# A change to a kernel

A Trainium2 kernel in Tile for eight cores. Each change is traced through the code before it is run; then its result is given, and at the end why.

## The inputs

From the reference program:

~~~python
kernel_name = 'mk_hybrid_d1_jaxref_r8_1bcb6a'
~~~

The reference program's inputs, by name, type and shape, before any split over the cores:

~~~text
L0_attn_a_hidden_states: bfloat16 [4, 512, 256]
L0_attn_a_Wq: bfloat16 [256, 256]
L0_attn_a_bq: bfloat16 [256]
L0_attn_a_Wk: bfloat16 [256, 256]
L0_attn_a_bk: bfloat16 [256]
L0_attn_a_Wv: bfloat16 [256, 256]
L0_attn_a_bv: bfloat16 [256]
L0_attn_a_Wo: bfloat16 [256, 256]
L0_attn_a_bo: bfloat16 [256]
L0_attn_a_latent_keys: bfloat16 [64, 256]
L0_attn_b_Wq: bfloat16 [256, 256]
L0_attn_b_Wk: bfloat16 [256, 256]
L0_attn_b_Wv: bfloat16 [256, 256]
L0_attn_b_Wo: bfloat16 [256, 256]
L0_attn_b_Wg1: bfloat16 [8, 256]
L0_attn_b_Wg2: bfloat16 [256, 8]
L0_attn_b_o_norm_weight: bfloat16 [8]
L0_ffn_Wsh_up: bfloat16 [2, 256, 128]
L0_ffn_Wsh_down: bfloat16 [2, 128, 256]
L0_ffn_Wrt_up: bfloat16 [16, 256, 128]
L0_ffn_Wrt_down: bfloat16 [16, 128, 256]
L0_ffn_W_router: bfloat16 [256, 16]
~~~

## The kernel

This version passes the check below.

~~~python
import math
import numpy as np
import ml_dtypes
import concourse.bass as bass
from concourse import mybir
from concourse.replica_groups import get_cc_xor_peer_info
F32 = mybir.dt.float32
BF16 = mybir.dt.bfloat16
F16 = mybir.dt.float16
ALU = mybir.AluOpType
ACTF = mybir.ActivationFunctionType
AX = mybir.AxisListType
BIG = 1e30
MASK16 = 60000.0
SAFE = 28.0
N_EXP = 16
PTW = 768
OFF_A, OFF_B = 64, 576
Q_LO = (0, 64, 128, 192)
def input_shard_spec():
    return {"L0_attn_a_hidden_states": (("core_a", "core_b"), None, None)}
def _parity_tables():
    inv = 1.0 / 10000.0 ** (np.arange(0, 8, 2, dtype=np.float32) / np.float32(8))
    fut = np.zeros((2, 128, 2, 128), np.float32)
    rot = np.zeros((2, 128, 6, 16), np.float32)
    r = np.arange(128)
    def cs(chunk):
        pos = (chunk * 32 + r % 32).astype(np.float32)
        f = pos[:, None] * inv[None, :].astype(np.float32)
        c, s = np.cos(f), np.sin(f)
        return np.concatenate([c, c, -s, s], 1)
    for p in range(2):
        for t in range(2):
            chunk = 2 * (4 * t + r // 32) + p
            rot[p, :, t] = cs(chunk) * np.float32(1.0 / math.sqrt(8))
            for n in range(16):
                b, w = n // 4, n % 4
                kc = 2 * (2 * b + w % 2) + (p if w < 2 else 1 - p)
                fut[p, n, t] = np.where(kc == chunk, BIG, np.where(kc > chunk, -BIG, 0.0))
        for b in range(4):
            w = r // 32
            rot[p, :, 2 + b] = cs(2 * (2 * b + w % 2) + np.where(w < 2, p, 1 - p))
    return fut.reshape(2, 128, 256).astype(ml_dtypes.bfloat16), rot.reshape(2, 128, 96).astype(np.float16)
def _const_tables():
    r = np.arange(128)
    ident = np.eye(128, dtype=np.float32)
    tri = np.where(np.arange(64)[None, :] >= (r % 64)[:, None], 3.0e38, 0.0)
    ind = (r[:, None] // 32 == np.arange(4)[None, :]) / 32.0
    m8 = (r[:, None] // 16 == np.arange(8)[None, :]) * 1.0
    m16 = (r[:, None] // 8 == np.arange(16)[None, :]) * 1.0
    kc = np.zeros((128, 4, 24), np.float32)
    for b in range(4):
        kc[r, b, 4 * b + r // 32] = -MASK16
        kc[:, b, 16] = 256.0
    e0 = np.zeros((128, 128), np.float32)
    e0[0] = 1.0
    rsc = np.where((r % 32 >= 8) & (r % 32 < 24), MASK16, 1.0).astype(np.float32)[:, None]
    t16 = np.concatenate([ident, ind, kc.reshape(128, 96), e0], 1).astype(np.float16)
    pick = (r[:, None] == (np.arange(256) % 16)[None, :]) * 1.0
    tb = np.concatenate([ident, tri, m8, m16, pick], 1).astype(ml_dtypes.bfloat16)
    causal = np.zeros((128, 2, 512), np.float32)
    for t in range(2):
        for q in range(128):
            i = 4 * t + q // 32
            c0 = 128 * (i // 2) + 32 * (i % 2)
            causal[q, t, c0 + q % 32 + 1:c0 + 32] = -BIG
    return t16, tb, rsc, causal.astype(ml_dtypes.bfloat16)
def kernel(tc, ins, outs):
    from contextlib import ExitStack
    nc = tc.nc
    with ExitStack() as es:
        _body(tc, nc, ins, outs[0], es)
def _body(tc, nc, ins, out, es):
    V, S, G, T = nc.vector, nc.scalar, nc.gpsimd, nc.tensor
    W = {k.replace("L0_", ""): v for k, v in ins.items()}
    cpool = es.enter_context(tc.sbuf_pool(name="const", bufs=1))
    wpool = es.enter_context(tc.sbuf_pool(name="work", bufs=2))
    spool = es.enter_context(tc.sbuf_pool(name="small", bufs=4))
    mpool = es.enter_context(tc.sbuf_pool(name="mid", bufs=4))
    psum = es.enter_context(tc.psum_pool(name="psum", bufs=6))
    pacc = es.enter_context(tc.psum_pool(name="pacc", bufs=1))
    ET = mybir.EngineType
    def ct(shape, dt=BF16, name=None):
        return cpool.tile(shape, dt, name=name)
    def ps(shape, dt=F32, name="ps"):
        return psum.tile(shape, dt, tag="ps", name=name)
    prep_n = [0]
    def ps2(shape, dt=F32, name="psp"):
        prep_n[0] ^= 1
        return pacc.tile(shape, dt, tag=f"acc{prep_n[0]}", name=name)
    xown = ct([128, 2, 256], F16, name="xown")
    xpar = ct([128, 2, 256], F16, name="xpar")
    xkv = ct([128, 2, 4, 2, 64], F16, name="xkv")
    gath = [nc.dram_tensor(f"gathered{t}", [4, 256, 256], BF16) for t in range(2)]
    gview = [g.rearrange("b (i q s) d -> b q i s d", i=4, q=2, s=32) for g in gath]
    rank = nc.sync.snap(nc.sync.partition_id())
    par = nc.sync.snap(rank % 2)
    xin = ct([128, 2, 256], name="xin")
    xsrc = W["attn_a_hidden_states"][0].rearrange("(t i q s) d -> q t i s d", t=2, i=4, q=2, s=32)
    for t in range(2):
        nc.sync.dma_start(
            out=xin[:, t, :],
            in_=xsrc[bass.ds(par, 1), t].rearrange("q i s d -> (q i) s d"),
        )
    t16_np, tb_np, rsc_np, causal_np = _const_tables()
    fut_np, rot_np = _parity_tables()
    tb_d = nc.inline_tensor(tb_np, name="const_bf16")
    t16_d = nc.inline_tensor(t16_np, name="const_f16")
    rsc_d = nc.inline_tensor(rsc_np, name="const_f32")
    fut_d = nc.inline_tensor(fut_np, name="future_tables")
    rot_d = nc.inline_tensor(rot_np, name="rope_tables")
    tb = ct([128, tb_np.shape[1]], name="tb")
    t16 = ct([128, t16_np.shape[1]], F16, name="t16")
    rsc = ct([128, 1], F32, name="rsc")
    fut = ct([128, 2, 128], name="fut")
    rot = ct([128, 96], F16, name="rot")
    lat = ct([64, 256], name="lat")
    ident, tri, m8, m16, pick = tb[:, 0:128], tb[:, 128:192], tb[:, 192:200], tb[:, 200:216], tb[:, 216:472]
    ident16, ind = t16[:, 0:128], t16[:, 128:132]
    kconst = t16[:, 132:228].rearrange("p (b c) -> p b c", b=4)
    e0 = t16[:, 228:356]
    def load2(name, eng):
        t = ct([128, 2, 256], name="w_" + name)
        eng.dma_start(out=t[:], in_=W[name].rearrange("(t p) f -> p t f", p=128))
        return t
    nc.scalar.dma_start(out=tb[:], in_=tb_d[:])
    nc.scalar.dma_start(out=lat[:], in_=W["attn_a_latent_keys"][:, :])
    wq_a = load2("attn_a_Wq", nc.scalar)
    wo_a = load2("attn_a_Wo", nc.scalar)
    nc.sync.dma_start(out=t16[:], in_=t16_d[:])
    bqv = ct([128, 2, 2], name="bqv")
    nc.sync.dma_start(out=bqv[:, 0, :], in_=W["attn_a_bq"].rearrange("(t p) -> p t", p=128))
    wv_a = load2("attn_a_Wv", nc.sync)
    nc.sync.dma_start(out=bqv[:, 1, :], in_=W["attn_a_bv"].rearrange("(t p) -> p t", p=128))
    bo = ct([1, 256], name="bo")
    nc.sync.dma_start(out=bo[:], in_=W["attn_a_bo"].rearrange("(o f) -> o f", o=1))
    wr = ct([128, 2, 16], name="wr")
    nc.sync.dma_start(out=wr[:], in_=W["ffn_W_router"].rearrange("(p k) e -> p k e", k=2))
    wup = ct([128, 18, 2, 128], name="wup")
    wdn = ct([128, 18, 256], name="wdn")
    nc.sync.dma_start(out=wup[:, 0:2], in_=W["ffn_Wsh_up"].rearrange("e (p k) d -> p e k d", k=2))
    nc.sync.dma_start(out=wdn[:, 0:2], in_=W["ffn_Wsh_down"].rearrange("e p h -> p e h"))
    wq_b = load2("attn_b_Wq", nc.sync)
    wk_b = load2("attn_b_Wk", nc.sync)
    wv_b = load2("attn_b_Wv", nc.sync)
    wo_b = load2("attn_b_Wo", nc.sync)
    wg1 = ct([8, 256], name="wg1")
    nc.sync.dma_start(out=wg1[:], in_=W["attn_b_Wg1"][:, :])
    wg2 = ct([128, 2, 8], name="wg2")
    nc.sync.dma_start(out=wg2[:], in_=W["attn_b_Wg2"].rearrange("(t p) r -> p t r", p=128))
    for q in range(2):
        sl = slice(8 * q, 8 * q + 8)
        nc.sync.dma_start(out=wup[:, 2 + 8 * q:10 + 8 * q], in_=W["ffn_Wrt_up"][sl].rearrange("e (p k) d -> p e k d", k=2))
        nc.sync.dma_start(out=wdn[:, 2 + 8 * q:10 + 8 * q], in_=W["ffn_Wrt_down"][sl].rearrange("e p h -> p e h"))
    nc.sync.dma_start(out=rsc[:], in_=rsc_d[:])
    nc.sync.dma_start(out=fut[:], in_=fut_d[bass.ds(par, 1)].rearrange("q p (t c) -> (q p) t c", t=2))
    nc.sync.dma_start(out=rot[:], in_=rot_d[bass.ds(par, 1)].rearrange("q p f -> (q p) f"))
    causal_d = nc.inline_tensor(causal_np, name="causal_table")
    causal = ct([128, 2, 512], name="causal")
    nc.sync.dma_start(out=causal[:], in_=causal_d[:])
    onorm = ct([128, 8], name="onorm")
    nc.sync.dma_start(out=onorm[:], in_=W["attn_b_o_norm_weight"][:].partition_broadcast(128))
    cc = es.enter_context(tc.collective(replica_groups=[list(range(8))], shared_outs=[xpar[:], gath[0][:], gath[1][:]], sems=3))
    es.enter_context(tc.manual_schedule(engines={ET.PE, ET.Activation, ET.DVE, ET.Pool}))
    mhalf = ct([128, 16], F32, name="mhalf")
    V.memset(mhalf[:], -0.5)
    rows = ct([128, 256], F16, name="rows")
    V.memset(rows[:], 0.0)
    gpad = ct([128, 2, 128], F16, name="gpad")
    V.memset(gpad[:], 0.0)
    Vt = ct([128, 4, 32, 9], name="Vt")
    V.memset(Vt[:, :, :, 8:9], 1.0)
    dummy = ct([128, 1], F32, name="dummy")
    Qt = ct([128, 2, 32, 32], F16, name="Qt")
    Kt = ct([128, 4, 32, 32], F16, name="Kt")
    PT = ct([128, 32, PTW], name="PT")
    G.memset(Qt[:], 0.0)
    def key_consts(bs):
        for b in bs:
            G.tensor_copy(out=Kt[:, b, :, 8:32], in_=kconst[:, b].unsqueeze(1).to_broadcast([128, 32, 24]))
    def kslice(ap, k):
        return ap.rearrange("p (c k) -> p k c", k=2)[:, k]
    def tcols(t):
        return slice(t * 128, (t + 1) * 128)
    class LN:
        def __init__(self, src, t):
            self.src, self.t = src[:, t], t
        def bn(self):
            st = spool.tile([128, 6], F32, name="st")
            self.mv = spool.tile([128, 2], F32, name="mv")
            V.bn_stats(out=st[:], in_=self.src)
            self.st = st
        def fin(self):
            V.bn_aggr(out=self.mv[:], in_=self.st[:])
            self.rs = spool.tile([128, 1], F32, name="rs")
            V.tensor_scalar(out=self.rs[:], in0=self.mv[:, 1:2], scalar1=1e-5, scalar2=None, op0=ALU.add)
            G.tensor_tensor(out=self.rs[:], in0=self.rs[:], in1=mhalf[:, 0:1], op=ALU.pow)
        def stats(self):
            self.bn()
            self.fin()
        def norm(self):
            self.xn = wpool.tile([128, 256], F16, name="xn")
            V.tensor_scalar(
                out=self.xn[:], in0=self.src, scalar1=self.mv[:, 0:1], scalar2=self.rs[:], op0=ALU.subtract, op1=ALU.mult
            )
        def transpose(self):
            self.px = ps([128, 2, 128], F16)
            for k in range(2):
                T.transpose(self.px[:, k], kslice(self.xn[:], k), ident16)
        def put(self, dst):
            self.transpose()
            V.tensor_copy(out=dst, in_=self.px[:])
        def rest(self, dst):
            self.norm()
            self.put(dst)
    S.activation(dummy[:], mhalf[:, 0:1], ACTF.Exp)
    pt = ps([128, 2, 64], BF16)
    for j in range(2):
        T.transpose(pt[:, j], lat[:, j * 128:(j + 1) * 128], ident[0:64, 0:64])
    latT = ct([128, 2, 64], name="latT")
    V.tensor_copy(out=latT[:], in_=pt[:])
    latbd = ct([128, 2, 8, 64], name="latbd")
    for j in range(2):
        (V, G)[j].tensor_tensor(
            out=latbd[:, j],
            in0=latT[:, j].unsqueeze(1).to_broadcast([128, 8, 64]),
            in1=m8.unsqueeze(2).to_broadcast([128, 8, 64]),
            op=ALU.mult,
        )
    x1 = ct([128, 2, 256], F32, name="x1")
    xnT = ct([128, 2, 256], F16, name="xnT1")
    ln = [LN(xin, t) for t in range(2)]
    ln[0].stats()
    G.memset(PT[:, :, 0:64], 0.0)
    amat = ct([128, 2, 1024], F16, name="amat")
    for j in range(2):
        for k in range(2):
            pa = ps([128, 512])
            T.matmul(pa[:], lhsT=kslice(wq_a[:, j], k), rhs=latbd[:, j], start=True, stop=True)
            S.activation(amat[:, k, j * 512:(j + 1) * 512], pa[:], ACTF.Copy, scale=0.25)
    def transpose_w(w, strided, alloc=ps2):
        pw = alloc([128, 2, 256], BF16)
        for a in range(2):
            for o in range(2):
                src = kslice(w[:, o], a) if strided else w[:, o, a * 128:(a + 1) * 128]
                T.transpose(pw[:, a, o * 128:(o + 1) * 128], src, ident)
        return pw
    pwo = transpose_w(wo_a, False)
    woTa = ct([128, 2, 256], name="woTa")
    S.copy(out=woTa[:], in_=pwo[:])
    bqb = ct([128, 2, 128], name="bqb")
    V.tensor_scalar(
        out=bqb[:], in0=bqv[:, 0, :].unsqueeze(2).to_broadcast([128, 2, 128]), scalar1=0.25, scalar2=None, op0=ALU.mult
    )
    ln[0].rest(xnT[:, :, tcols(0)])
    ln[1].stats()
    G.memset(PT[:, :, 512:576], 0.0)
    ln[1].norm()
    w01 = [ct([128, 16, 64], F16, name=f"w01_{t}") for t in range(2)]
    exs = [ct([128, 16, 64], F16, name=f"ex_{t}") for t in range(2)]
    units = [(t, hh) for t in range(2) for hh in range(2)]
    pls, v8s, d4s, rcs = {}, {}, {}, {}
    def logits(t, hh):
        pl = pls[t, hh] = ps([128, 8, 64])
        for k in range(2):
            T.matmul(pl[:], lhsT=xnT[:, k, tcols(t)], rhs=amat[:, k, hh * 512:(hh + 1) * 512], start=(k == 0), stop=False)
        T.matmul(pl[:], lhsT=bqb[:, hh], rhs=latbd[:, hh], start=False, stop=True)
    def maxes(t, hh):
        pl = pls[t, hh]
        v8 = v8s[t, hh] = ct([128, 8, 8], F32, name=f"v8_{t}{hh}")
        for h in range(8):
            V.max(out=v8[:, h], in_=pl[:, h])
        nm = d4s[t, hh, 0] = ct([128, 8], F32, name=f"nm_{t}{hh}")
        V.tensor_scalar(out=nm[:], in0=v8[:, :, 0], scalar1=-1.0, scalar2=None, op0=ALU.mult)
        d4 = d4s[t, hh] = ct([128, 8, 4], F32, name=f"d4_{t}{hh}")
        V.tensor_tensor(out=d4[:], in0=v8[:, :, 0:4], in1=v8[:, :, 0:1].to_broadcast([128, 8, 4]), op=ALU.subtract)
    def exps(t, hh):
        d4, nm = d4s[t, hh], d4s[t, hh, 0]
        S.activation(d4[:], d4[:], ACTF.Exp)
        for h in range(8):
            S.activation(exs[t][:, hh * 8 + h], pls[t, hh][:, h], ACTF.Exp, bias=nm[:, h:h + 1])
    def mask(t, hh):
        hsl = slice(hh * 8, hh * 8 + 8)
        V.tensor_tensor(
            out=w01[t][:, hsl], in0=pls[t, hh][:], in1=v8s[t, hh][:, :, 3:4].to_broadcast([128, 8, 64]), op=ALU.is_ge
        )
        s4 = spool.tile([128, 8], F32, name="s4")
        rc = spool.tile([128, 8], F16, name="rc")
        V.tensor_reduce(out=s4[:], in_=d4s[t, hh][:], axis=AX.X, op=ALU.add)
        with nc.allow_low_precision("softmax weights are kept in fp16"):
            V.reciprocal(out=rc[:], in_=s4[:])
        G.tensor_tensor(
            out=w01[t][:, hsl], in0=w01[t][:, hsl], in1=rc[:].unsqueeze(2).to_broadcast([128, 8, 64]), op=ALU.mult
        )
    def weigh(t, hh):
        hsl = slice(hh * 8, hh * 8 + 8)
        V.tensor_tensor(out=exs[t][:, hsl], in0=exs[t][:, hsl], in1=w01[t][:, hsl], op=ALU.mult)
    wTs = [ct([128, 8, 128], F16, name=f"wT{t}") for t in range(2)]
    def wtrans(t, q):
        pq = ps([128, 4, 128], F16)
        for u in range(4):
            T.transpose(pq[:, u], exs[t][:, (4 * q + u) * 2:(4 * q + u) * 2 + 2, :], ident16)
        return pq
    def wcopy(t, q, pq):
        (S.copy if q == 0 else V.tensor_copy)(out=wTs[t][:, 4 * q:4 * q + 4], in_=pq[:])
    bmat = ct([128, 8, 256], F16, name="bmat")
    cmat = ct([128, 2, 256], F16, name="cmat")
    pos = {}
    def attn_out(t, q):
        if q == 0:
            pos[t] = ps([128, 256])
            for k in range(2):
                T.matmul(pos[t][:], lhsT=xnT[:, k, tcols(t)], rhs=cmat[:, k], start=(k == 0), stop=False)
            T.matmul(pos[t][:], lhsT=e0, rhs=rows[:], start=False, stop=False)
        for kt in range(4 * q, 4 * q + 4):
            T.matmul(pos[t][:], lhsT=wTs[t][:, kt], rhs=bmat[:, kt], start=False, stop=(kt == 7))
        if q:
            V.tensor_tensor(out=x1[:, t], in0=pos[t][:], in1=xin[:, t], op=ALU.add)
    def bpart(kk):
        pb = ps2([128, 2, 256])
        for u in range(2):
            kt = 2 * kk + u
            T.matmul(
                pb[:, u], lhsT=latbd[:, kt // 4, (kt % 4) * 2:(kt % 4) * 2 + 2, :], rhs=woTa[:, kt // 4],
                start=True, stop=True,
            )
        S.copy(out=bmat[:, 2 * kk:2 * kk + 2], in_=pb[:])
    wqg = ct([128, 2, 512], name="wqg")
    wkv = ct([128, 2, 512], name="wkv")
    woTb = ct([128, 2, 256], name="woTb")
    wg2T = ct([8, 256], name="wg2T")
    def prep(w, strided, dst, alloc=ps2):
        pw = transpose_w(w, strided, alloc)
        S.copy(out=dst, in_=pw[:])
    def gate_weights():
        pg = ps([8, 256], BF16)
        for o in range(2):
            T.transpose(pg[:, o * 128:(o + 1) * 128], wg2[:, o], ident)
        S.copy(out=wg2T[:], in_=pg[:])
        pg2 = ps([128, 2, 256])
        for k in range(2):
            T.matmul(pg2[:, k], lhsT=kslice(wg1[:], k), rhs=wg2T[:], start=True, stop=True)
        S.copy(out=wqg[:, :, 256:512], in_=pg2[:])
    def warm(n):
        if n:
            pw = ps([128, 512], name="warm")
            for _ in range(n):
                T.matmul(pw[:, 0:256], lhsT=ident, rhs=wup[:, 2], start=True, stop=True)
    logits(0, 0)
    ln[1].transpose()
    bpart(0)
    bpart(1)
    logits(0, 1)
    maxes(0, 0)
    exps(0, 0)
    V.tensor_copy(out=xnT[:, :, tcols(1)], in_=ln[1].px[:])
    bpart(2)
    bpart(3)
    logits(1, 0)
    maxes(0, 1)
    exps(0, 1)
    logits(1, 1)
    pcm = ps2([128, 2, 256])
    for k in range(2):
        for j in range(2):
            T.matmul(pcm[:, k], lhsT=kslice(wv_a[:, j], k), rhs=woTa[:, j], start=(j == 0), stop=(j == 1))
    S.copy(out=cmat[:], in_=pcm[:])
    pbr = ps2([1, 256])
    for j in range(2):
        T.matmul(pbr[:], lhsT=bqv[:, 1, j:j + 1], rhs=woTa[:, j], start=(j == 0), stop=(j == 1))
    mask(0, 0)
    maxes(1, 0)
    exps(1, 0)
    mask(0, 1)
    key_consts((0, 1))
    weigh(0, 0)
    pq = wtrans(0, 0)
    wcopy(0, 0, pq)
    maxes(1, 1)
    exps(1, 1)
    S.activation(dummy[:], exs[1][:, 15, 0:1], ACTF.Gelu)
    V.tensor_tensor(out=rows[0:1], in0=pbr[:], in1=bo[:], op=ALU.add)
    weigh(0, 1)
    pq = wtrans(0, 1)
    mask(1, 0)
    wcopy(0, 1, pq)
    attn_out(0, 0)
    mask(1, 1)
    key_consts((2, 3))
    weigh(1, 0)
    attn_out(0, 1)
    pq = wtrans(1, 0)
    wcopy(1, 0, pq)
    prep(wq_b, True, wqg[:, :, 0:256])
    ln = [LN(x1, t) for t in range(2)]
    weigh(1, 1)
    pq = wtrans(1, 1)
    wcopy(1, 1, pq)
    ln[0].stats()
    prep(wk_b, True, wkv[:, :, 0:256])
    attn_out(1, 0)
    attn_out(1, 1)
    flag = ct([1, 1], mybir.dt.int32, name="flag")
    bound = {}
    def gram():
        pgr = bound["p"] = ps([128, 4, 128])
        for i in range(4):
            w = (wqg, wkv)[i // 2][:, :, 128 * (i % 2):128 * (i % 2) + 128]
            for k in range(2):
                T.matmul(pgr[:, i], lhsT=w[:, k], rhs=w[:, k], start=(k == 0), stop=(k == 1))
    def row_sums():
        mag = wpool.tile([128, 4, 128], BF16, name="mag")
        S.activation(mag[:], bound["p"][:], ACTF.Abs)
        prs = ps([128, 4, 16])
        for i in range(4):
            T.matmul(prs[:, i], lhsT=mag[:, i], rhs=m16, start=True, stop=True)
        bound["s"] = prs
    def decide():
        prs = bound["s"]
        mx = bound["m"] = spool.tile([128, 2], BF16, name="rowmax")
        V.tensor_reduce(out=mx[:], in_=prs[:].rearrange("p (w f) h -> p w (f h)", w=2), axis=AX.X, op=ALU.max)
        pt_ = ps([1, 2, 128], BF16, name="pbound")
        for i in range(2):
            T.transpose(pt_[:, i], bound["m"][:, i:i + 1], ident)
        top = spool.tile([1, 2], F32, name="top")
        V.tensor_reduce(out=top[:], in_=pt_[:], axis=AX.X, op=ALU.max)
        V.tensor_tensor(out=top[:, 0:1], in0=top[:, 0:1], in1=top[:, 1:2], op=ALU.mult)
        V.tensor_scalar(out=flag[:], in0=top[:, 0:1], scalar1=(SAFE * math.sqrt(8) / 256) ** 2, scalar2=None, op0=ALU.is_gt)
    def ffn(src, ln, emit, nw):
        xT = wpool.tile([128, 2, 256], F16, name="xT")
        gT = wpool.tile([128, 256], F16, name="gT")
        pr = ps([128, 2, 16], name="pr")
        r8 = spool.tile([128, 2, 8], F32, name="r8")
        th = spool.tile([128, 2, 16], F32, name="th")
        ln[1].bn()
        ln[0].norm()
        ln[1].fin()
        warm(nw[0])
        ln[0].put(xT[:, :, tcols(0)])
        warm(nw[3])
        for k in range(2):
            T.matmul(pr[:, 0], lhsT=xT[:, k, tcols(0)], rhs=wr[:, k], start=(k == 0), stop=(k == 1))
        warm(nw[1])
        ln[1].rest(xT[:, :, tcols(1)])
        warm(nw[2])
        for k in range(2):
            T.matmul(pr[:, 1], lhsT=xT[:, k, tcols(1)], rhs=wr[:, k], start=(k == 0), stop=(k == 1))
        mids = [None] * 9
        def up(i):
            pu = ps([128, 2, 256])
            for u in range(2):
                for k in range(2):
                    T.matmul(pu[:, u], lhsT=wup[:, 2 * i + u, k], rhs=xT[:, k], start=(k == 0), stop=(k == 1))
            mids[i] = cpool.tile([128, 2, 256], BF16, tag=f"mid_{i}", name=f"mid_{i}")
            S.activation(mids[i][:], pu[:], ACTF.Gelu)
        gates = {}
        def spread(i):
            gates[i] = mpool.tile([128, 2, 256], F16, name="gb")
            for u in range(2):
                V.stream_shuffle(out=gates[i][:, u].bitcast(F32), in_=gT[:].bitcast(F32), mask=[2 * i + u - 2] * 32)
        def weight(i, eng):
            eng.tensor_tensor(out=mids[i][:], in0=mids[i][:], in1=gates[i][:], op=ALU.mult)
        def down(i, t):
            for u in range(2):
                e = 2 * i + u
                T.matmul(acc[t][:], lhsT=mids[i][:, u, tcols(t)], rhs=wdn[:, e], start=(e == 0), stop=(e == 17))
        for t in range(2):
            V.max(out=r8[:, t], in_=pr[:, t])
        V.tensor_tensor(out=th[:], in0=pr[:], in1=r8[:, :, 0:1].to_broadcast([128, 2, 16]), op=ALU.subtract)
        S.activation(th[:], th[:], ACTF.Tanh, scale=0.5)
        top2 = spool.tile([128, 2, 16], F32, name="top2")
        re = spool.tile([128, 2, 16], F32, name="re")
        rsum = spool.tile([128, 2], F32, name="rsum")
        V.tensor_tensor(out=top2[:], in0=pr[:], in1=r8[:, :, 1:2].to_broadcast([128, 2, 16]), op=ALU.is_ge)
        V.tensor_scalar(out=re[:], in0=th[:], scalar1=-1.0, scalar2=1.0, op0=ALU.mult, op1=ALU.add)
        V.reciprocal(out=re[:], in_=re[:])
        V.scalar_tensor_tensor(out=re[:], in0=th[:], scalar=1.0, in1=re[:], op0=ALU.add, op1=ALU.mult)
        V.tensor_reduce(out=rsum[:], in_=re[:], axis=AX.X, op=ALU.add)
        V.tensor_tensor(out=top2[:], in0=top2[:], in1=re[:], op=ALU.mult)
        V.reciprocal(out=rsum[:], in_=rsum[:])
        V.tensor_tensor(
            out=gpad[:].rearrange("p t (q c) -> p t q c", q=4)[:, :, :, 0:16],
            in0=top2[:].unsqueeze(2).to_broadcast([128, 2, 4, 16]),
            in1=rsum[:].unsqueeze(2).unsqueeze(3).to_broadcast([128, 2, 4, 16]), op=ALU.mult,
        )
        acc = [pacc.tile([128, 256], F32, tag=f"acc{t}", name=f"acc{t}") for t in range(2)]
        for i in range(5):
            up(i)
        pg = ps([128, 256], F16)
        for t in range(2):
            T.transpose(pg[:, tcols(t)], gpad[:, t], ident16)
        V.tensor_copy(out=gT[:], in_=pg[:])
        for i in range(5, 9):
            up(i)
        for i in (1, 3, 5, 7):
            spread(i)
            spread(i + 1)
            weight(i, V)
            weight(i + 1, G if i < 5 else V)
        order = [(i, t) for i in range(4) for t in range(2)]
        order += [(4, 0), (5, 0), (6, 0), (4, 1), (7, 0), (8, 0)]
        order += [(i, 1) for i in range(5, 9)]
        for i, t in order:
            down(i, t)
            if (i, t) == (8, 0):
                emit(0, acc[0])
        emit(1, acc[1])
    x2 = ct([128, 2, 256], F32, name="x2")
    ln3 = []
    def emit1(t, a):
        V.tensor_tensor(out=x2[:, t], in0=a[:], in1=x1[:, t], op=ALU.add)
        ln3.append(LN(x2, t))
        ln3[t].bn()
        if t:
            ln3[0].norm()
        ln3[t].fin()
    ffn(x1, ln, emit1, nw=(2, 4, 3, 2))
    gram()
    gate_weights()
    prep(wv_b, True, wkv[:, :, 256:512], ps)
    for t in range(2):
        ln3[t].transpose()
        px = ln3[t].px
        if not t:
            ln3[1].norm()
        V.tensor_copy(out=xown[:, :, tcols(t)], in_=px[:])
        S.copy(out=xkv[:, :, 2 * t:2 * t + 2, 0], in_=px[:].rearrange("p k (b s) -> p k b s", b=2))
    row_sums()
    decide()
    prep(wo_b, False, woTb[:], ps)
    inc0 = 16
    for arm in tc.SwitchCoreId([mybir.EngineType.Pool], n=256):
        peer = get_cc_xor_peer_info(arm.logical, 1, node_id_4=arm.node_id_4)
        inc0 = bin(peer.peer_dma_mask).count("1")
        cc.remote_dma(
            xpar[:].rearrange("p k t -> p (k t)"), xown[:].rearrange("p k t -> p (k t)"),
            remote_sem=cc.sems[0], pid=peer.peer_pid, routing_id=peer.peer_routing_id, dma_engine_mask=peer.peer_dma_mask,
        )
    cc.wait_inc(cc.sems[0], inc0, acquire=[xpar[:]])
    qc = ct([128, 2, 256], F16, name="qc")
    kc = ct([128, 4, 256], F16, name="kc")
    sig = ct([128, 2, 256], F32, name="sig")
    def rope(pq, i, dst, cmp):
        raw = wpool.tile([128, 2, 32, 8], F16, name="raw")
        S.copy(out=raw[:].rearrange("p i h d -> p (i h d)"), in_=pq.rearrange("p i c -> p (i c)"))
        a = wpool.tile([128, 2, 32, 8], F16, name="ra")
        b = wpool.tile([128, 2, 32, 8], F16, name="rb")
        cs = rot[:, 16 * i:16 * i + 32].rearrange("p (i c) -> p i c", i=2)
        def tab(lo, hi):
            return cs[:, :, lo:hi].unsqueeze(2).to_broadcast([128, 2, 32, hi - lo])
        cv = cmp.rearrange("p i (h d) -> p i h d", d=8)
        V.tensor_tensor(out=a[:], in0=raw[:], in1=tab(0, 8), op=ALU.mult)
        V.tensor_tensor(out=b[:, :, :, 0:4], in0=raw[:, :, :, 4:8], in1=tab(8, 12), op=ALU.mult)
        V.tensor_tensor(out=b[:, :, :, 4:8], in0=raw[:, :, :, 0:4], in1=tab(12, 16), op=ALU.mult)
        V.tensor_tensor(out=cv, in0=a[:], in1=b[:], op=ALU.add)
        G.tensor_copy(out=dst, in_=cv)
    def project(src, w):
        pp = ps([128, 2, 256], name="pp")
        for i in range(2):
            for k in range(2):
                T.matmul(pp[:, i], lhsT=src(k, i), rhs=w(k), start=(k == 0), stop=(k == 1))
        return pp
    qTc = ct([128, 2, 256], F16, name="qTc")
    pq = project(lambda k, i: xown[:, k, tcols(i)], lambda k: wqg[:, k, 0:256])
    rope(pq[:], 0, Qt[:, :, :, 0:8], qc[:])
    pgg = project(lambda k, i: xown[:, k, tcols(i)], lambda k: wqg[:, k, 256:512])
    S.activation(sig[:], pgg[:], ACTF.Tanh, scale=0.5)
    S.activation(dummy[:], sig[:, 1, 0:1], ACTF.Exp)
    unsafe = nc.values_load(flag[0:1, 0:1], engines=(ET.PE, ET.DVE), min_val=0, max_val=1)
    V.tensor_copy(out=xkv[:, :, :, 1], in_=xpar[:].rearrange("p k (b s) -> p k b s", b=4))
    raws = []
    for b in (0, 2):
        pk = project(lambda k, i: xkv[:, k, b + i], lambda k: wkv[:, k, 0:256])
        raw = wpool.tile([128, 2, 32, 8], F16, name="rawk")
        S.copy(out=raw[:].rearrange("p i h d -> p (i h d)"), in_=pk[:].rearrange("p i c -> p (i c)"))
        raws.append(raw)
    pqc = ps([128, 2, 256], F16)
    for t in range(2):
        for f in range(2):
            T.transpose(pqc[:, f, tcols(t)], qc[:, t, 128 * f:128 * f + 128], ident16)
    S.copy(out=qTc[:], in_=pqc[:])
    def vproj(b):
        pv_ = project(lambda k, i: xkv[:, k, b + i], lambda k: wkv[:, k, 256:512])
        S.copy(out=Vt[:, b:b + 2, :, 0:8], in_=pv_[:].rearrange("p i (h d) -> p i h d", d=8))
    vproj(0)
    pkm = pacc.tile([128, 2, 16], F32, tag="acc0", name="pkm")
    kbd = ct([128, 2, 16, 16], F16, name="kbd")
    pgts = [None, None]
    def rope_k(j, f):
        hs = slice(16 * f, 16 * f + 16)
        raw = raws[j]
        a = wpool.tile([128, 2, 16, 8], F16, name="ka")
        b = wpool.tile([128, 2, 16, 8], F16, name="kb")
        cs = rot[:, 32 + 32 * j:64 + 32 * j].rearrange("p (i c) -> p i c", i=2)
        def tab(lo, hi):
            return cs[:, :, lo:hi].unsqueeze(2).to_broadcast([128, 2, 16, hi - lo])
        V.tensor_tensor(out=a[:], in0=raw[:, :, hs], in1=tab(0, 8), op=ALU.mult)
        V.tensor_tensor(out=b[:, :, :, 0:4], in0=raw[:, :, hs, 4:8], in1=tab(8, 12), op=ALU.mult)
        V.tensor_tensor(out=b[:, :, :, 4:8], in0=raw[:, :, hs, 0:4], in1=tab(12, 16), op=ALU.mult)
        cv = kc[:, 2 * j:2 * j + 2, 128 * f:128 * f + 128].rearrange("p i (h d) -> p i h d", d=8)
        V.tensor_tensor(out=cv, in0=a[:], in1=b[:], op=ALU.add)
        G.tensor_copy(out=Kt[:, 2 * j:2 * j + 2, hs, 0:8], in_=cv)
    def kmean(f):
        for b in range(4):
            T.matmul(pkm[:, f, 4 * b:4 * b + 4], lhsT=kc[:, b, 128 * f:128 * f + 128], rhs=ind, start=True, stop=True)
    def block_diag(f):
        V.tensor_tensor(
            out=kbd[:, f], in0=pkm[:, f].unsqueeze(1).to_broadcast([128, 16, 16]),
            in1=m16.unsqueeze(2).to_broadcast([128, 16, 16]), op=ALU.mult,
        )
    def gate_future(f):
        if f:
            pgts[f] = pacc.tile([128, 2, 16, 16], F32, tag="acc1", name="pgt1")
        else:
            pgts[f] = ps([128, 2, 16, 16], name="pgt")
        for t in range(2):
            T.matmul(pgts[f][:, t], lhsT=fut[:, t], rhs=pick, start=(t == 0), stop=False)
    def gate_scores(f):
        for t in range(2):
            T.matmul(pgts[f][:, t], lhsT=qTc[:, f, tcols(t)], rhs=kbd[:, f], start=False, stop=(t == 1))
    KT = ct([128, 8, 512], F16, name="KT")
    QT = ct([128, 8, 256], F16, name="QT")
    g8 = ct([128, 2, 32, 8], F32, name="g8")
    thr = ct([128, 2, 32], F32, name="thr")
    gts = ct([128, 2, 16, 16], F32, name="gts")
    def gating(gp):
        hs = slice(8 * gp, 8 * gp + 8)
        src = pgts[0] if gp < 2 else gts
        h0 = 16 * (gp // 2)
        for t in range(2):
            for h in range(8 * gp, 8 * gp + 8):
                V.max(out=g8[:, t, h], in_=src[:, t, h - h0])
        V.tensor_scalar(out=thr[:, :, hs], in0=g8[:, :, hs, 3], scalar1=-1e29, scalar2=None, op0=ALU.max)
        V.tensor_tensor(
            out=Qt[:, :, hs, 8:24], in0=src[:, :, 8 * gp - h0:8 * gp - h0 + 8],
            in1=thr[:, :, hs].unsqueeze(3).to_broadcast([128, 2, 8, 16]), op=ALU.is_lt,
        )
    def ktrans(gp, eng=None):
        pk = ps([128, 2, 512], F16, name="pk")
        for v in range(2):
            g = 2 * gp + v
            for b in range(4):
                T.transpose(pk[:, v, b * 128:(b + 1) * 128], Kt[:, b, 4 * g:4 * g + 4, :], ident16)
        (eng or (S.copy if gp < 2 else V.tensor_copy))(out=KT[:, 2 * gp:2 * gp + 2], in_=pk[:])
    def qtrans(gp):
        pq = ps([128, 2, 256], F16, name="pq")
        for v in range(2):
            g = 2 * gp + v
            for t in range(2):
                T.transpose(pq[:, v, tcols(t)], Qt[:, t, 4 * g:4 * g + 4, :], ident16)
        V.tensor_scalar(out=QT[:, 2 * gp:2 * gp + 2], in0=pq[:], scalar1=rsc[:], scalar2=None, op0=ALU.mult)
    po = [pacc.tile([128, 32, 9], F32, tag=f"acc{t}", name=f"po{t}") for t in range(2)]
    def scores(p):
        g, j = 2 * (p // 2), 2 * (p % 2)
        rr = [slice(32 * (j + u), 32 * (j + u) + 32) for u in range(2)]
        sa = {(v, u): ps([128, 448], name="sa") for v in range(2) for u in range(2)}
        sb = [ps([128, 2, 192], name="sb") for u in range(2)]
        def mm(dst, v, u, k0, q0):
            T.matmul(dst, lhsT=KT[rr[u], g + v, k0:k0 + 128], rhs=QT[rr[u], g + v, q0:256], start=True, stop=True)
        for v in range(2):
            for u in range(2):
                mm(sa[v, u][:, 192:448], v, u, 0, 0)
            for u in range(2):
                mm(sa[v, u][:, 0:192], v, u, 128, 64)
            for u in range(2):
                S.activation(PT[:, 4 * (g + v) + j + u, 64:512], sa[v, u][:], ACTF.Exp)
        for v in range(2):
            for u in range(2):
                mm(sb[u][:, v, 64:192], v, u, 256, 128)
            for u in range(2):
                mm(sb[u][:, v, 0:64], v, u, 384, 192)
        for u in range(2):
            h0 = 4 * g + j + u
            hs = slice(h0, h0 + 5, 4)
            S.activation(PT[:, hs, 576:768], sb[u][:], ACTF.Exp)
    def mins(p):
        g, j = 2 * (p // 2), 2 * (p % 2)
        for u in range(2):
            h0 = 4 * g + j + u
            hs = slice(h0, h0 + 5, 4)
            w1 = PT[0:64, hs, 64:448].rearrange("p h (a c) -> p h a c", a=2)[:, :, :, 0:64]
            w2 = PT[0:64, hs, 576:704].rearrange("p h (a c) -> p h a c", a=2)
            for w in (w1, w2):
                V.tensor_tensor(
                    out=w, in0=w, in1=tri[0:64].unsqueeze(1).unsqueeze(1).to_broadcast([64, 2, 2, 64]), op=ALU.min
                )
    def pv(p):
        g, j = 2 * (p // 2), 2 * (p % 2)
        for h in (4 * g + j, 4 * g + j + 4, 4 * g + j + 1, 4 * g + j + 5):
            for t, o, b, st, sp in (
                (0, 0, 1, True, False), (0, 256, 0, False, True),
                (1, 128, 1, True, False), (1, 384, 0, False, False), (1, 512, 3, False, False), (1, 640, 2, False, True),
            ):
                T.matmul(po[t][:, h], lhsT=PT[:, h, o:o + 128], rhs=Vt[:, b, h], start=st, stop=sp)
    fin = ct([128, 2, 256], F16, name="fin")
    finT = ct([128, 2, 256], F16, name="finT")
    def epilogue(f, tail):
        hf = slice(16 * f, 16 * f + 16)
        fs = slice(128 * f, 128 * f + 128)
        mss, sqs = [], []
        for t in range(2):
            sq = wpool.tile([128, 16, 9], F32, name="sq")
            S.activation(sq[:], po[t][:, hf], ACTF.Square)
            sqs.append(sq)
        for t in range(2):
            sq = sqs[t]
            ms = spool.tile([128, 16], F32, name="ms")
            V.tensor_reduce(out=ms[:], in_=sq[:, :, 0:8], axis=AX.X, op=ALU.add)
            V.scalar_tensor_tensor(out=ms[:], in0=sq[:, :, 8], scalar=8e-6, in1=ms[:], op0=ALU.mult, op1=ALU.add)
            if tail:
                S.activation(ms[:], ms[:], ACTF.Sqrt, scale=0.5)
            else:
                V.tensor_scalar(out=ms[:], in0=ms[:], scalar1=0.5, scalar2=None, op0=ALU.mult)
                G.tensor_tensor(out=ms[:], in0=ms[:], in1=mhalf[:], op=ALU.pow)
            mss.append(ms)
        yield
        for t in range(2):
            ms = mss[t]
            if tail:
                V.reciprocal(out=ms[:], in_=ms[:])
            on = wpool.tile([128, 16, 8], F32, name="on")
            V.tensor_tensor(out=on[:], in0=po[t][:, hf, 0:8], in1=ms[:].unsqueeze(2).to_broadcast([128, 16, 8]), op=ALU.mult)
            V.tensor_tensor(out=fin[:, t, fs], in0=on[:].rearrange("p h d -> p (h d)"), in1=sig[:, t, fs], op=ALU.mult)
        yield
        for t in range(2):
            pf = ps([128, 128], F16)
            T.transpose(pf[:], fin[:, t, fs], ident16)
            (S.copy if tail and t == 0 else V.tensor_copy)(out=finT[:, f, tcols(t)], in_=pf[:])
    gate_future(0)
    rope_k(0, 0)
    rope_k(1, 0)
    kmean(0)
    block_diag(0)
    gate_scores(0)
    vproj(2)
    rope_k(0, 1)
    ktrans(0)
    gating(0)
    rope_k(1, 1)
    ktrans(1)
    qtrans(0)
    gate_future(1)
    kmean(1)
    block_diag(1)
    V.scalar_tensor_tensor(
        out=sig[:].rearrange("p t (h d) -> p (t h) d", d=8), in0=sig[:].rearrange("p t (h d) -> p (t h) d", d=8),
        scalar=1.0, in1=onorm[:].unsqueeze(1).to_broadcast([128, 64, 8]), op0=ALU.add, op1=ALU.mult,
    )
    with tc.If(unsafe > 0):
        pg1 = ps([128, 2, 16, 16], name="pg1")
        for t in range(2):
            T.matmul(pg1[:, t], lhsT=fut[:, t], rhs=pick, start=True, stop=False)
            T.matmul(pg1[:, t], lhsT=qTc[:, 1, tcols(t)], rhs=kbd[:, 1], start=False, stop=True)
        V.tensor_copy(out=gts[:], in_=pg1[:])
        for gp in range(1, 4):
            gating(gp)
            qtrans(gp)
        for gp in range(2, 4):
            ktrans(gp, V.tensor_copy)
        rmax = ct([128, 2, 32], F32, name="rmax")
        for h in range(32):
            r = slice(32 * (h % 4), 32 * (h % 4) + 32)
            for t in range(2):
                pm = ps([128, 512], name="pm")
                T.matmul(pm[:], lhsT=ident, rhs=causal[:, t], start=True, stop=False)
                T.matmul(pm[:], lhsT=QT[r, h // 4, tcols(t)], rhs=KT[r, h // 4, :], start=False, stop=True)
                V.tensor_reduce(out=rmax[:, t, h:h + 1], in_=pm[:], axis=AX.X, op=ALU.max)
        V.tensor_scalar(out=Qt[:, :, :, 24], in0=rmax[:], scalar1=-1.0 / 256, scalar2=None, op0=ALU.mult)
        qtrans(0)
    ep = epilogue(0, False)
    for p in range(8):
        if p >= 2:
            pv(p - 2)
        if p == 5:
            next(ep)
        scores(p)
        if p == 0:
            gating(1)
        if p == 1:
            gate_scores(1)
            V.tensor_copy(out=gts[:], in_=pgts[1][:])
        if p in (2, 4):
            gating(p // 2 + 1)
        if p % 2 == 1 and p < 6:
            qtrans(p // 2 + 1)
        mins(p)
        if p in (2, 4):
            ktrans(1 + p // 2)
    S.activation(dummy[:], PT[:, 31, 767:768], ACTF.Sqrt)
    pv(6)
    next(ep)
    pv(7)
    for _ in ep:
        pass
    ep = epilogue(1, True)
    next(ep)
    S.activation(dummy[:], mhalf[:, 0:1], ACTF.Gelu)
    for _ in ep:
        pass
    x3 = ct([128, 2, 256], F32, name="x3")
    ln5 = []
    for t in range(2):
        pw = ps([128, 256])
        for f in range(2):
            T.matmul(pw[:], lhsT=finT[:, f, tcols(t)], rhs=woTb[:, f], start=(f == 0), stop=(f == 1))
        V.tensor_tensor(out=x3[:, t], in0=pw[:], in1=x2[:, t], op=ALU.add)
        ln5.append(LN(x3, t))
        if t == 0:
            ln5[t].stats()
    x4 = ct([128, 2, 256], name="x4")
    def emit2(t, a):
        V.tensor_tensor(out=x4[:, t], in0=a[:], in1=x3[:, t], op=ALU.add)
        for arm in tc.SwitchCoreId([mybir.EngineType.Pool], n=256):
            me = arm.logical % 8
            if me:
                peer = get_cc_xor_peer_info(arm.logical, me, node_id_4=arm.node_id_4)
                cc.remote_dma(
                    gview[t][me // 2, me % 2], x4[:, t],
                    remote_sem=cc.sems[1 + t], pid=peer.peer_pid, routing_id=peer.peer_routing_id,
                    dma_engine_mask=peer.peer_dma_mask,
                )
            else:
                n = 0
                for r in range(1, 8):
                    p = get_cc_xor_peer_info(arm.logical + r, r, node_id_4=arm.node_id_4)
                    n += bin(p.peer_dma_mask).count("1")
                cc.wait_inc(cc.sems[1 + t], n, acquire=[gath[t][:]])
    ffn(x3, ln5, emit2, nw=(10, 3, 2, 2))
    ov = out.rearrange("b (t i q s) d -> b q t i s d", t=2, i=4, q=2, s=32)
    with tc.If(rank < 1):
        for t in range(2):
            nc.sync.dma_start(out=ov[0, 0, t], in_=x4[:, t])
        for t in range(2):
            nc.sync.dma_start(out=out[1:4, 256 * t:256 * t + 256], in_=gath[t][1:4])
            nc.sync.dma_start(out=ov[0, 1, t], in_=gview[t][0, 1])
~~~

## The check

Each version is built for the chip and then run in the instruction-level simulator with its race detector on. The run must end, and the outputs must be finite and agree with the reference within bounds. A version can fail by a data race, a semaphore race, a deadlock, NaN or inf, wrong values, a read of memory that it has not written, or a refusal by the build. The simulator fills memory that was never written with NaN and refuses most reads of bytes that still belong to an earlier tile. Tile gives a tile its slot at its first write; tiles of one tag take their slots in the order in which the code first writes them, while other ready work may be reordered; a deadlock over slots is found when the kernel is built. The race detector takes semaphore waits and drains, with what follows from them, as order. Queue order serves between TensorE's matmuls and transposes, except in the row-tile case below; on another engine it does not order a compute instruction's write after an earlier compute instruction's read, whatever the distance. It also counts as data races, when nothing orders them, two engines on one PSUM bank and 32-partition quadrant, reads included; two matmuls from different row tiles of one tiling mode into one bank and quadrant; and two Pool instructions in which different Q7 cores both read or both write the same 16 partitions, the cores being counted from each operand's start partition. A wait on an engine's compute instruction covers its earlier compute instructions. Most reads of SBUF or PSUM bytes last written under another tensor's name are refused, padding included.

## Change 1, to the kernel above

~~~diff
--- before.py
+++ after.py
@@ -90,7 +90,6 @@
         return pacc.tile(shape, dt, tag=f"acc{prep_n[0]}", name=name)
     xown = ct([128, 2, 256], F16, name="xown")
     xpar = ct([128, 2, 256], F16, name="xpar")
-    xkv = ct([128, 2, 4, 2, 64], F16, name="xkv")
     gath = [nc.dram_tensor(f"gathered{t}", [4, 256, 256], BF16) for t in range(2)]
     gview = [g.rearrange("b (i q s) d -> b q i s d", i=4, q=2, s=32) for g in gath]
     rank = nc.sync.snap(nc.sync.partition_id())
@@ -524,10 +523,6 @@
         if not t:
             ln3[1].norm()
         V.tensor_copy(out=xown[:, :, tcols(t)], in_=px[:])
-        S.copy(out=xkv[:, :, 2 * t:2 * t + 2, 0], in_=px[:].rearrange("p k (b s) -> p k b s", b=2))
-    row_sums()
-    decide()
-    prep(wo_b, False, woTb[:], ps)
     inc0 = 16
     for arm in tc.SwitchCoreId([mybir.EngineType.Pool], n=256):
         peer = get_cc_xor_peer_info(arm.logical, 1, node_id_4=arm.node_id_4)
@@ -560,33 +555,53 @@
             for k in range(2):
                 T.matmul(pp[:, i], lhsT=src(k, i), rhs=w(k), start=(k == 0), stop=(k == 1))
         return pp
+    def half_project(pp, side, b, w):
+        x = (xown, xpar)[side]
+        for i in range(2):
+            for k in range(2):
+                T.matmul(
+                    pp[64 * side:64 * side + 64, i], lhsT=x[:, k, 64 * (b + i):64 * (b + i) + 64], rhs=w(k),
+                    start=(k == 0), stop=(k == 1),
+                )
+    def wk(k):
+        return wkv[:, k, 0:256]
+    def wv(k):
+        return wkv[:, k, 256:512]
     qTc = ct([128, 2, 256], F16, name="qTc")
     pq = project(lambda k, i: xown[:, k, tcols(i)], lambda k: wqg[:, k, 0:256])
     rope(pq[:], 0, Qt[:, :, :, 0:8], qc[:])
+    pks = [ps([128, 2, 256], name="pk0"), ps([128, 2, 256], name="pk1")]
+    for j in range(2):
+        half_project(pks[j], 0, 2 * j, wk)
     pgg = project(lambda k, i: xown[:, k, tcols(i)], lambda k: wqg[:, k, 256:512])
     S.activation(sig[:], pgg[:], ACTF.Tanh, scale=0.5)
     S.activation(dummy[:], sig[:, 1, 0:1], ACTF.Exp)
-    unsafe = nc.values_load(flag[0:1, 0:1], engines=(ET.PE, ET.DVE), min_val=0, max_val=1)
-    V.tensor_copy(out=xkv[:, :, :, 1], in_=xpar[:].rearrange("p k (b s) -> p k b s", b=4))
-    raws = []
-    for b in (0, 2):
-        pk = project(lambda k, i: xkv[:, k, b + i], lambda k: wkv[:, k, 0:256])
-        raw = wpool.tile([128, 2, 32, 8], F16, name="rawk")
-        S.copy(out=raw[:].rearrange("p i h d -> p (i h d)"), in_=pk[:].rearrange("p i c -> p (i c)"))
-        raws.append(raw)
+    row_sums()
+    decide()
+    pvs = [ps2([128, 2, 256], name="pv0"), ps2([128, 2, 256], name="pv1")]
+    for j in range(2):
+        half_project(pvs[j], 0, 2 * j, wv)
     pqc = ps([128, 2, 256], F16)
     for t in range(2):
         for f in range(2):
             T.transpose(pqc[:, f, tcols(t)], qc[:, t, 128 * f:128 * f + 128], ident16)
     S.copy(out=qTc[:], in_=pqc[:])
-    def vproj(b):
-        pv_ = project(lambda k, i: xkv[:, k, b + i], lambda k: wkv[:, k, 256:512])
-        S.copy(out=Vt[:, b:b + 2, :, 0:8], in_=pv_[:].rearrange("p i (h d) -> p i h d", d=8))
+    prep(wo_b, False, woTb[:], ps)
+    unsafe = nc.values_load(flag[0:1, 0:1], engines=(ET.PE, ET.DVE), min_val=0, max_val=1)
+    raws = []
+    for j in range(2):
+        half_project(pks[j], 1, 2 * j, wk)
+        raw = wpool.tile([128, 2, 32, 8], F16, name="rawk")
+        S.copy(out=raw[:].rearrange("p i h d -> p (i h d)"), in_=pks[j][:].rearrange("p i c -> p (i c)"))
+        raws.append(raw)
+    def vproj(j):
+        half_project(pvs[j], 1, 2 * j, wv)
+        S.copy(out=Vt[:, 2 * j:2 * j + 2, :, 0:8], in_=pvs[j][:].rearrange("p i (h d) -> p i h d", d=8))
     vproj(0)
     pkm = pacc.tile([128, 2, 16], F32, tag="acc0", name="pkm")
     kbd = ct([128, 2, 16, 16], F16, name="kbd")
     pgts = [None, None]
-    def rope_k(j, f):
+    def rope_k(j, f, copy=G.tensor_copy):
         hs = slice(16 * f, 16 * f + 16)
         raw = raws[j]
         a = wpool.tile([128, 2, 16, 8], F16, name="ka")
@@ -599,7 +614,7 @@
         V.tensor_tensor(out=b[:, :, :, 4:8], in0=raw[:, :, hs, 0:4], in1=tab(12, 16), op=ALU.mult)
         cv = kc[:, 2 * j:2 * j + 2, 128 * f:128 * f + 128].rearrange("p i (h d) -> p i h d", d=8)
         V.tensor_tensor(out=cv, in0=a[:], in1=b[:], op=ALU.add)
-        G.tensor_copy(out=Kt[:, 2 * j:2 * j + 2, hs, 0:8], in_=cv)
+        copy(out=Kt[:, 2 * j:2 * j + 2, hs, 0:8], in_=cv)
     def kmean(f):
         for b in range(4):
             T.matmul(pkm[:, f, 4 * b:4 * b + 4], lhsT=kc[:, b, 128 * f:128 * f + 128], rhs=ind, start=True, stop=True)
@@ -623,18 +638,18 @@
     g8 = ct([128, 2, 32, 8], F32, name="g8")
     thr = ct([128, 2, 32], F32, name="thr")
     gts = ct([128, 2, 16, 16], F32, name="gts")
-    def gating(gp):
-        hs = slice(8 * gp, 8 * gp + 8)
-        src = pgts[0] if gp < 2 else gts
-        h0 = 16 * (gp // 2)
-        for t in range(2):
-            for h in range(8 * gp, 8 * gp + 8):
+    def gate_mask(src, h0, lo, n):
+        hs = slice(lo, lo + n)
+        for t in range(2):
+            for h in range(lo, lo + n):
                 V.max(out=g8[:, t, h], in_=src[:, t, h - h0])
         V.tensor_scalar(out=thr[:, :, hs], in0=g8[:, :, hs, 3], scalar1=-1e29, scalar2=None, op0=ALU.max)
         V.tensor_tensor(
-            out=Qt[:, :, hs, 8:24], in0=src[:, :, 8 * gp - h0:8 * gp - h0 + 8],
-            in1=thr[:, :, hs].unsqueeze(3).to_broadcast([128, 2, 8, 16]), op=ALU.is_lt,
+            out=Qt[:, :, hs, 8:24], in0=src[:, :, lo - h0:lo - h0 + n],
+            in1=thr[:, :, hs].unsqueeze(3).to_broadcast([128, 2, n, 16]), op=ALU.is_lt,
         )
+    def gating(gp):
+        gate_mask(pgts[0] if gp < 2 else gts, 16 * (gp // 2), 8 * gp, 8)
     def ktrans(gp, eng=None):
         pk = ps([128, 2, 512], F16, name="pk")
         for v in range(2):
@@ -642,13 +657,16 @@
             for b in range(4):
                 T.transpose(pk[:, v, b * 128:(b + 1) * 128], Kt[:, b, 4 * g:4 * g + 4, :], ident16)
         (eng or (S.copy if gp < 2 else V.tensor_copy))(out=KT[:, 2 * gp:2 * gp + 2], in_=pk[:])
-    def qtrans(gp):
+    def qtrans(gp, vs=(0, 1)):
         pq = ps([128, 2, 256], F16, name="pq")
-        for v in range(2):
+        for v in vs:
             g = 2 * gp + v
             for t in range(2):
                 T.transpose(pq[:, v, tcols(t)], Qt[:, t, 4 * g:4 * g + 4, :], ident16)
-        V.tensor_scalar(out=QT[:, 2 * gp:2 * gp + 2], in0=pq[:], scalar1=rsc[:], scalar2=None, op0=ALU.mult)
+        n = len(vs)
+        V.tensor_scalar(
+            out=QT[:, 2 * gp + vs[0]:2 * gp + vs[0] + n], in0=pq[:, vs[0]:vs[0] + n], scalar1=rsc[:], scalar2=None, op0=ALU.mult
+        )
     po = [pacc.tile([128, 32, 9], F32, tag=f"acc{t}", name=f"po{t}") for t in range(2)]
     def scores(p):
         g, j = 2 * (p // 2), 2 * (p % 2)
@@ -726,36 +744,21 @@
             pf = ps([128, 128], F16)
             T.transpose(pf[:], fin[:, t, fs], ident16)
             (S.copy if tail and t == 0 else V.tensor_copy)(out=finT[:, f, tcols(t)], in_=pf[:])
-    gate_future(0)
-    rope_k(0, 0)
-    rope_k(1, 0)
-    kmean(0)
-    block_diag(0)
-    gate_scores(0)
-    vproj(2)
-    rope_k(0, 1)
-    ktrans(0)
-    gating(0)
-    rope_k(1, 1)
-    ktrans(1)
-    qtrans(0)
-    gate_future(1)
-    kmean(1)
-    block_diag(1)
-    V.scalar_tensor_tensor(
-        out=sig[:].rearrange("p t (h d) -> p (t h) d", d=8), in0=sig[:].rearrange("p t (h d) -> p (t h) d", d=8),
-        scalar=1.0, in1=onorm[:].unsqueeze(1).to_broadcast([128, 64, 8]), op0=ALU.add, op1=ALU.mult,
-    )
-    with tc.If(unsafe > 0):
-        pg1 = ps([128, 2, 16, 16], name="pg1")
-        for t in range(2):
-            T.matmul(pg1[:, t], lhsT=fut[:, t], rhs=pick, start=True, stop=False)
-            T.matmul(pg1[:, t], lhsT=qTc[:, 1, tcols(t)], rhs=kbd[:, 1], start=False, stop=True)
-        V.tensor_copy(out=gts[:], in_=pg1[:])
-        for gp in range(1, 4):
-            gating(gp)
-            qtrans(gp)
-        for gp in range(2, 4):
+    def true_maxima():
+        for j in range(2):
+            rope_k(j, 1, V.tensor_copy)
+        kmean(1)
+        block_diag(1)
+        for f in range(2):
+            pg1 = ps([128, 2, 16, 16], name="pg1")
+            for t in range(2):
+                T.matmul(pg1[:, t], lhsT=fut[:, t], rhs=pick, start=True, stop=False)
+                T.matmul(pg1[:, t], lhsT=qTc[:, f, tcols(t)], rhs=kbd[:, f], start=False, stop=True)
+            V.tensor_copy(out=gts[:], in_=pg1[:])
+            for gp in (2 * f, 2 * f + 1):
+                gate_mask(gts, 16 * f, 8 * gp, 8)
+                qtrans(gp)
+        for gp in range(4):
             ktrans(gp, V.tensor_copy)
         rmax = ct([128, 2, 32], F32, name="rmax")
         for h in range(32):
@@ -766,7 +769,29 @@
                 T.matmul(pm[:], lhsT=QT[r, h // 4, tcols(t)], rhs=KT[r, h // 4, :], start=False, stop=True)
                 V.tensor_reduce(out=rmax[:, t, h:h + 1], in_=pm[:], axis=AX.X, op=ALU.max)
         V.tensor_scalar(out=Qt[:, :, :, 24], in0=rmax[:], scalar1=-1.0 / 256, scalar2=None, op0=ALU.mult)
-        qtrans(0)
+    gate_future(0)
+    rope_k(0, 0)
+    rope_k(1, 0)
+    kmean(0)
+    block_diag(0)
+    with tc.If(unsafe > 0):
+        true_maxima()
+    gate_scores(0)
+    vproj(1)
+    ktrans(0)
+    rope_k(0, 1)
+    for v in range(2):
+        gate_mask(pgts[0], 0, 4 * v, 4)
+        qtrans(0, (v,))
+    rope_k(1, 1)
+    ktrans(1)
+    gate_future(1)
+    kmean(1)
+    block_diag(1)
+    V.scalar_tensor_tensor(
+        out=sig[:].rearrange("p t (h d) -> p (t h) d", d=8), in0=sig[:].rearrange("p t (h d) -> p (t h) d", d=8),
+        scalar=1.0, in1=onorm[:].unsqueeze(1).to_broadcast([128, 64, 8]), op0=ALU.add, op1=ALU.mult,
+    )
     ep = epilogue(0, False)
     for p in range(8):
         if p >= 2:
~~~

### Trace

1. The hunks, in order.
   - `xkv` and its S.copy and V.tensor_copy writers go.
   - `row_sums`, `decide` and `prep(wo_b)` move below the exchange.
   - `half_project` is new. It writes `pp[64*side:64*side+64, i]` straight from `xown` or `xpar`.
   - `pks` (two tiles of tag `ps`) and `pvs` (two `ps2` tiles) are written in two visits. `vproj` now takes j.
   - `rope_k` gains `copy`. `gating` is split into `gate_mask`, and `qtrans` takes `vs`.
   - The If moves ahead of `gate_scores(0)` and becomes `true_maxima`. `ktrans(0)` and the head-wise `qtrans(0,(v,))` follow it.

2. Layout. The old `xkv[:, k, b]` held 64 own columns, then 64 of the peer, so output partitions 0-63 were own and 64-127 peer. Now `lhsT=x[:, k, 64*(b+i):64*(b+i)+64]` is 64 wide. For j=1, i=1, b+i is 3 and columns 192:256 are read, the last of 256. Side 0 lands in 0-63 and side 1 in 64-127, so rows of `raw` and `Vt` mean what they meant. F16 against BF16 `wkv` is the old operand mix.

3. Are the written bits safe? A [128,2,256] fp32 tile is 2048 bytes, one bank. Side 0: i=0,k=0 starts and clears the bits of quadrants 0-1; k=1 adds; i=1,k=0 clears again, but i=0 is complete and its data stays. Much later side 1 starts at partition 64 and clears quadrants 2-3 only. The Trainium skill's PSUM page states that a start clears bits, not data, over the bank times the quadrants written. Side 0 therefore survives, and every byte is written before the S.copy reads.

4. Are the matmuls legal and unraced? K is 128 from partition 0 and M is 64, with output at partition 0 or 64. The skill's TensorE page wants starts at 0/32/64/96, matching the column tile. Both sides use the same rows, so no two row tiles meet in the bank. No other engine touches `pks` or `pvs` between the visits. S reads after side 1, by Tile's dependency.

5. Which tags do `pv0` and `pv1` get? This decides whether `pkm`, on `acc0` with one slot, can ever be written: `kmean(0)` comes before `vproj(1)` but after `vproj(0)`. The `ps2` calls so far are: `transpose_w(wo_a)` 1, `bpart` four times 5, `pcm` 6, `pbr` 7, `prep(wq_b)` 8, `prep(wk_b)` 9. `prep(wv_b)` and `prep(wo_b)` pass `ps`. The toggle starts at 0 and call 1 gives acc1, so call 10 gives acc0. Hence `pv0` is acc0 and `pv1` acc1. `pkm` needs `pv0` released, which `vproj(0)`'s S.copy does. `pgts[1]` on acc1 is first written in `gate_future(1)`, after `vproj(1)`. The reverse parity would have been a cycle; this one is not.

6. Later users of those tags. `ffn`'s `acc0`/`acc1` are released by `emit1` before `pvs` is written. `po` is first written by `pv(0)` at p=2, after `block_diag(1)` read `pkm` and after the p=1 copy of `pgts[1]`.

7. The six `ps` slots. `gram` now holds its bank until `row_sums`. Then come `px` twice, `pq`, `pk0`, `pk1`, `pgg`. Live at worst: gram, pq, pk0, pk1, pgg, which is five. The px tiles are gone once V and S copy them. `prs` takes the sixth or a freed one, and gram is freed by the Abs that precedes `prs`. `pt_`, `pqc` and the `prep(wo_b)` tile then pass through with only pk0 and pk1 held. A strict six-deep ring would put `pq` on gram's bank, whose Abs sits behind S's copy of `pq`, and that would be a cycle. Slots are taken at first write from those free, so a long-lived tile does not block others while some are free.

8. Does any engine wait circularly on the exchange? Pool reaches `wait_inc` after the remote DMA, which needs `xown`. Pool's Qt copy from `rope` comes after it. PE's first use of `xpar` is side 1, after `prep(wo_b)`; nothing before it on PE, S or V needs Pool's later copies. `pqc` reads `qc`, written by V. `acquire=[xpar[:]]` orders PE's reads, replacing the removed V copy's wait.

9. `flag`. `decide` writes it on V before `values_load` in code order; PE and DVE load it. Its inputs `wqg[:, :, 0:256]` and `wkv[:, :, 0:256]` were consumed in `gram`, which did not move.

10. Inside the If, engines must be PE and DVE. `rope_k(j, 1, V.tensor_copy)` avoids Pool, and `ktrans(gp, V.tensor_copy)` avoids S. `kmean`, `block_diag`, `gate_mask`, `qtrans` and `rmax` use T and V. `block_diag(0)` ran before, so `kbd[:, 0]` exists for f=0, and `block_diag(1)` runs inside for f=1. `qTc` is complete.

11. The open group of `pgts[0]` across the If: `pg1` and `pm` sit in other banks, since `pgts[0]` keeps its slot until `gating(1)`. The later `gate_scores(0)` still finds its bits set. `pvs[1]` likewise holds its side 0 half.

12. After the If, f=1 is recomputed: `rope_k(0,1)` and `rope_k(1,1)` by V, with the copy into `Kt` by Pool, then `kmean(1)` and `block_diag(1)`. S's `ktrans(0)` rewrites KT written by V in the If, and Pool rewrites Kt likewise. These are tracked tile accesses; how Tile joins engines outside the If is not printed. Column 24 of Qt carries the maxima into every later `qtrans`; `qtrans(0)` after the If covers heads 0-7.

13. Head-wise gating. v=0: `gate_mask(pgts[0], 0, 0, 4)` fills heads 0-3, and `qtrans(0,(0,))` transposes `Qt[:, t, 0:4]`, writing `pq[:, 0]` and `QT[:, 0:1]`. v=1: heads 4-7, `pq[:, 1]`, `QT[:, 1:2]`. Only the written half of each `pq` is read. `gating(1)` at p=0 gets h0=0, lo=8; gp=3 gets gts, h0=16, lo=24, slice 8:16. These match the old slices.

14. Weighing. The riskiest access is the two-visit accumulation tiles: `pv1` outlives `pkm`'s first write, and `pk0` and `pk1` live through four other tiles. The toggle count puts `pv0` on acc0, and `vproj(0)` before `kmean(0)` closes it. What remains is a slot cycle in `ps` and the conditional block's joins to S and Pool. No fault is found, so the forecast is a pass.

Verdict before the run: it passes the check (chance of passing: 80 in 100).

### Result

The version deadlocked.

~~~text
concourse.bass_interp.DeadlockException: Deadlock detected!
Tile pg1_1151 (needed by I-1131, BassTileConditionalBlock from kernel.py::777) is waiting for a slot of tag 'ps' of pool 'psum' (bufs=6); only 1 of that tag's slots is held (by pgt_1109), but this control-flow block can't start until as many are free as its body uses.
If the tiles on a line above must be live at the same time, raise bufs= for their tag or give some of them another tag.
Core 0, ins I-1557, InstMatmult from kernel.py::635 deadlocked waiting for instruction I-1131, BassTileConditionalBlock from kernel.py::777 to start in instruction I-1557
Core 0, ins I-1558, InstMatmult from kernel.py::635 deadlocked waiting for instruction I-1557, InstMatmult from kernel.py::635 to start in instruction I-1558
Core 0, ins I-1559, InstMatmult from kernel.py::562 deadlocked waiting for instruction I-1558, InstMatmult from kernel.py::635 to start in instruction I-1559
Core 0, ins I-1560, InstMatmult from kernel.py::562 deadlocked waiting for instruction I-1559, InstMatmult from kernel.py::562 to start in instruction I-1560
Core 0, ins I-1561, InstMatmult from kernel.py::562 deadlocked waiting for instruction I-1560, InstMatmult from kernel.py::562 to start in instruction I-1561
Core 0, ins I-1563, InstTensorCopy from kernel.py::599 deadlocked waiting for instruction I-1560, InstMatmult from kernel.py::562 to complete in instruction I-1563
Core 0, ins I-1563, InstTensorCopy from kernel.py::599 deadlocked waiting for instruction I-1562, InstMatmult from kernel.py::562 to complete in instruction I-1563
Core 0, ins I-1565, InstMatmult from kernel.py::658 deadlocked waiting for instruction I-1553, InstMatm
~~~

## Trying a fix

The block of line 777, I-1131, is `with tc.If(unsafe > 0):`. It may start only when as many `ps` slots are free as its body uses. `pgt_1109` holds one: `gate_future(0)` writes it before the block, and its group goes on in `gate_scores(0)` (line 635, I-1557 and I-1558) behind the block. The body draws `pg1`, `pq`, `pk` and 64 `pm` tiles, likely all six slots, so block and `pgt` wait for each other. Lines 562, 599 and 658 are `half_project`, the `vproj` copy and `ktrans` queued behind; the message is cut there. The change set this off by putting the If ahead of `gate_scores(0)` with a body that no longer reads `pgts[0]`; the old body read it in `gating(1)` and so likely counted its slot. A repair must keep `pgt` unwritten until the block ends. Moving `gate_future(0)` does so without changing the pools.

~~~diff
--- before.py
+++ after.py
@@ -770,5 +770,4 @@
                 V.tensor_reduce(out=rmax[:, t, h:h + 1], in_=pm[:], axis=AX.X, op=ALU.max)
         V.tensor_scalar(out=Qt[:, :, :, 24], in0=rmax[:], scalar1=-1.0 / 256, scalar2=None, op0=ALU.mult)
-    gate_future(0)
     rope_k(0, 0)
     rope_k(1, 0)
@@ -777,4 +776,5 @@
     with tc.If(unsafe > 0):
         true_maxima()
+    gate_future(0)
     gate_scores(0)
     vproj(1)
~~~

All six `ps` slots are free at the block, since `pgt` was the only holder, and the group opens and continues after it. `pkm` and `pv1` stay on `acc0` and `acc1`, and the body asks for no new tile of those tags. Behind the block `pgt` leaves five slots for `scores(0)`, as in the passing kernel. What remains is a fault hidden behind the deadlock, such as a race around the two-visit tiles or the block's joins; a pass is more likely. Chance of passing: 80 in 100.

The patched version passed the check.

The run confirms that no deadlock over slots is left with `gate_future(0)` below the block; it was not run on a chip. The patch cures the fault for the check and gives up only the two `pick` matmuls' place ahead of the block. "A repair must keep `pgt` unwritten until the block ends" is too strong: a body that uses at most five `ps` tiles would also serve. How the body's slots are counted stays unproven.

## Why change 1 failed

The deciding rule comes from the message: a block can't start until as many slots of a tag are free as its body uses. A tile that is written before the block, not used in its body and released behind it is safe only if the other slots of its tag suffice for the body. In the kernel before the change the tile also lived across the If, but `gating(1)` in the body read it, which likely made it count among the body's own; the counting is not printed.

On a chip. The build stops while the instructions are being ordered, so no program exists and nothing reaches a chip.

The trace in hindsight. Step 11 had the fault in hand: "`pg1` and `pm` sit in other banks, since `pgts[0]` keeps its slot until `gating(1)`". It asked only whether the written bits survive, and took it that the body could do with the other five slots.

Step 7 supplied that assumption, "a long-lived tile does not block others while some are free", and ended its slot count before the If. That holds for single instructions, not for a block. Counting there would have shown one slot held and 74 `ps` tiles in `true_maxima`: two `pg1`, four from `qtrans`, four from `ktrans` and 64 `pm`. The old body's read of `pgts[0]`, gone from the new one, was a visible difference.

The list in step 7 also left out the `ps` tiles of `gate_weights` and `prep(wv_b)`; they are short-lived and do not change its count of live tiles. Step 7 is also wrong that S still copies the `px` tiles: the change removed that S.copy, so V's copy into `xown` alone releases them. Step 8 speaks of Pool reaching `wait_inc`; that call only declares the coming count and holds no engine, so the later reads and writes of `xpar` wait, and the conclusion of the step stands.

Step 14 named a `ps` slot cycle as a remaining risk but did not follow it to the If. It also miscounted: `pk0` and `pk1` live through five other `ps` tiles, not four, namely `pgg`, `prs`, `pt_`, `pqc` and the `prep(wo_b)` tile. The two-visit tiles that it called riskiest stand unchanged in the patched version, which passed.

To carry over. When a change moves a Tile `If` between the first write and the last read of a pool tile, or takes the last use of such a tile out of the block's body, check whether the slots left in that tile's tag cover all that the body uses, since the block can't start until as many are free.
